# A change to a kernel

A Trainium2 kernel in raw Bass. Each change is traced through the code before it is run; then its result is given, and at the end why.

## The inputs

The reference program's inputs, by name, type and shape:

~~~text
L0_attn_x: float32 [2, 2048, 256]
L0_attn_w_attn: float32 [768, 256]
L0_attn_b_attn: float32 [768]
L0_attn_w_proj: float32 [256, 256]
L0_attn_b_proj: float32 [256]
L0_ffn_w_red: float32 [256, 16]
L0_ffn_wg: float32 [8, 16]
L0_ffn_w1: float32 [8, 256, 1024]
L0_ffn_b1: float32 [8, 1024]
L0_ffn_w2: float32 [8, 1024, 256]
L0_ffn_b2: float32 [8, 256]
L1_attn_mask: bool [4, 512]
L1_attn_W_qk: float32 [256, 1024]
L1_attn_W_v: float32 [256, 256]
L1_attn_W_out: float32 [256, 256]
L1_attn_b_out: float32 [256]
L1_attn_conv: float32 [8, 21]
L1_ffn_U1: float32 [256, 64]
L1_ffn_V1: float32 [64, 1024]
L1_ffn_b1: float32 [1024]
L1_ffn_U2: float32 [1024, 64]
L1_ffn_V2: float32 [64, 256]
L1_ffn_b2: float32 [256]
~~~

## The kernel

This version passes the check below. Parts that the changes do not touch are left out, as marked.

~~~python
from contextlib import ExitStack
import concourse.bass as bass
from concourse import mybir
F32 = mybir.dt.float32
BF16 = mybir.dt.bfloat16
I32 = mybir.dt.int32
ALU = mybir.AluOpType
ACT = mybir.ActivationFunctionType
AX = mybir.AxisListType
P = 128
CHUNK = 512
EPS = 1e-5
BIG = 1e30
def hold(engine, c):
    engine.sem_inc(c.passed, 1)
# ... lines 16 to 29 left out
def layernorm_transpose(nc, c, layer, X, XT):
    with ExitStack() as ctx:
        sb = lambda n, s, d=F32: ctx.enter_context(nc.sbuf_tensor(f"{layer}_{n}", s, d))
        sem = lambda n: c.sem(f"{layer}_{n}")
# ... lines 34 to 41 left out
        xt_ps = ctx.enter_context(nc.psum_tensor(f"{layer}_ln_xt_ps", [P, 2, 2, CHUNK], F32))
# ... lines 43 to 120 left out
def project_qkv0(nc, c, XT, w_attn, b_attn, QS0, KS0, V0):
    NH, HD = 16, 16
    C = NH * HD
    SCALE = HD ** -0.5
    with ExitStack() as ctx:
        sb = lambda n, s, d=F32: ctx.enter_context(nc.sbuf_tensor(n, s, d))
        sem = c.sem
# ... lines 128 to 138 left out
        proj_ps = ctx.enter_context(nc.psum_tensor("p0_proj", [P, 4, CHUNK], F32))
        v_ps = ctx.enter_context(nc.psum_tensor("p0_v_ps", [P, 4, CHUNK], F32))
# ... lines 141 to 243 left out
def experts_and_penalties(nc, c, XT, X, w_red, wg, w1, b1, w2, b2, QS0, KS0, FFQ, FFK):
    NB, T, NH, HD = 2, 2048, 16, 16
    ROWS = 6 * HD
    BUDGET = int(T * 0.2) - 1
    tri = lambda k: k * (k + 1) // 2
    ff_chunks = lambda b, q4, t: b * 40 + 4 * tri(q4) + t * (q4 + 1)
    blocks = lambda b, q4: b * 4 + q4
    NE, F, GD, D = 8, 1024, 16, 256
    NT = 32
    NF = F // P
    with ExitStack() as ctx:
        sb = lambda n, s, d=F32: ctx.enter_context(nc.sbuf_tensor(n, s, d))
        sem = c.sem
        ps = lambda n, s: ctx.enter_context(nc.psum_tensor(n, s, F32))
# ... lines 258 to 277 left out
        S = sb("s_S", [P, T])
        carry = sb("s_carry", [P, T])
        FF = sb("s_FF", [P, 4, T])
        FFT = sb("s_FFT", [P, T // P, CHUNK])
# ... lines 282 to 298 left out
        order_set, exp_done, y_scaled, y_added = sem("order_set"), sem("exp_done"), sem("y_scaled"), sem("y_added")
# ... lines 300 to 393 left out
        with nc.Block() as block:
            @block.sync
            def _(sp):
                with sp.Fori(0, NB) as b:
                    for q4 in range(4):
                        e, u, W = blocks(b, q4), q4 % 2, CHUNK * (q4 + 1)
# ... lines 400 to 412 left out
            def _(pool):
                pool.sem_inc(y_added, 2)
                pool.sem_inc(ff_free, 1)
                with pool.Fori(0, NB) as b:
                    for q4 in range(4):
# ... lines 418 to 449 left out
                        for t in range(4):
                            n_keys = (4 * q4 + t + 1) * P
# ... lines 452 to 463 left out
            def _(act):
                act.sem_inc(y_done, 1)
                with act.Fori(0, NB) as b:
                    for q4 in range(4):
# ... lines 468 to 484 left out
                        for J in range(4 * (q4 + 1)):
                            c0 = max(0, J - 4 * q4) * P
# ... lines 487 to 489 left out
            def _(pe):
# ... lines 491 to 494 left out
                with pe.Fori(0, NB) as b:
                    for q4 in range(4):
                        nch, nj = q4 + 1, 4 * (q4 + 1)
# ... lines 498 to 540 left out
                        pe.wait_ge(ff_final, (blocks(b, q4) + 1) * 4)
                        for J in range(nj):
                            if J >= 4:
                                pe.wait_ge(fft_done, b * 40 + 4 * tri(q4) + J - 3)
                            for t in range(max(0, J - 4 * q4), 4):
                                last = pe.transpose(y_ps[:, J % 4, t * P:(t + 1) * P], FF[:, t, J * P:(J + 1) * P], c.ident[:])
                            last.then_inc(fft_ready, 1)
                        pe.wait_ge(fft_done, b * 40 + 4 * tri(q4) + nj)
            @block.vector
            def _(dve):
                with dve.Fori(0, NB) as b:
                    for q4 in range(4):
                        nch = q4 + 1
                        bi = blocks(b, q4)
                        dve.wait_ge(ff_free, bi + 1)
                        for t in range(4):
                            for ch in range(nch):
                                n = ff_chunks(b, q4, t) + ch
                                k = t * nch + ch
# ... lines 560 to 562 left out
                                if have:
                                    dve.wait_ge(ff_done, n)
                                    old = slice(ch * CHUNK, ch * CHUNK + have)
                                    dve.tensor_tensor(FF[:, t, old], y_ps[:, 2 * (k % 2), 0:have], carry[:, old], ALU.add)
                                    m = dve.tensor_tensor(carry[:, old], y_ps[:, 2 * (k % 2) + 1, 0:have], carry[:, old], ALU.add)
                                if have < w:
                                    new = slice(ch * CHUNK + have, ch * CHUNK + w)
                                    dve.tensor_copy(FF[:, t, new], y_ps[:, 2 * (k % 2), have:w])
# ... lines 571 to 576 left out
                        dve.wait_ge(ff_masked, (bi + 1) * 4)
                        hold(dve, c)
                        with dve.Fori(0, NBIT) as i:
# ... lines 580 to 584 left out
                            for t in range(t0, 4):
                                n_keys = (4 * q4 + t + 1) * P
                                if t >= t0 + 2:
                                    dve.wait_ge(chain, v + t - t0)
                                dve.tensor_scalar((less, equal)[t % 2][:, 0:n_keys], FF[:, t, 0:n_keys], cand[:].bitcast(F32)[:, t:t + 1], 0.0,
                                                  ALU.is_lt, ALU.add, accum_out=below[:, t:t + 1]).then_inc(chain, 1)
# ... lines 591 to 594 left out
                            hold(dve, c)
# ... lines 596 to 598 left out
                        for t in range(t0, 4):
                            n_keys = (4 * q4 + t + 1) * P
                            th = thr[:].bitcast(F32)[:, t:t + 1]
                            v = s1 + (t - t0) * 7
                            dve.tensor_scalar(equal[:, 0:n_keys], FF[:, t, 0:n_keys], th, None, ALU.is_equal)
                            dve.tensor_scalar(less[:, 0:n_keys], FF[:, t, 0:n_keys], th, 0.0, ALU.is_lt, ALU.add,
                                              accum_out=below[:, t:t + 1]).then_inc(chain, 1)
                            dve.wait_ge(chain, v + 1)
                            dve.tensor_scalar(need[:, t:t + 1], below[:, t:t + 1], -1.0, float(BUDGET), ALU.mult, ALU.add).then_inc(chain, 1)
                            dve.tensor_tensor_scan(S[:, 0:n_keys], c.ones[:, 0:1].broadcast_to([P, n_keys]), equal[:, 0:n_keys], 0.0,
                                                   ALU.mult, ALU.add).then_inc(chain, 1)
                            dve.wait_ge(chain, v + 3)
                            dve.scalar_tensor_tensor(equal[:, 0:n_keys], S[:, 0:n_keys], need[:, t:t + 1], equal[:, 0:n_keys],
                                                     ALU.is_le, ALU.mult).then_inc(chain, 1)
                            dve.wait_ge(chain, v + 4)
                            dve.tensor_tensor(less[:, 0:n_keys], less[:, 0:n_keys], equal[:, 0:n_keys], ALU.add).then_inc(chain, 1)
                            dve.wait_ge(chain, v + 5)
                            dve.tensor_scalar(less[:, 0:n_keys], less[:, 0:n_keys], 0.5, BIG, ALU.is_lt, ALU.mult).then_inc(chain, 1)
                            dve.wait_ge(chain, v + 6)
                            dve.tensor_tensor(FF[:, t, 0:n_keys], FF[:, t, 0:n_keys], less[:, 0:n_keys], ALU.add).then_inc(chain, 1)
                            dve.wait_ge(chain, v + 7)
                        dve.sem_inc(kept, 1)
        with nc.Block() as block:
            @block.tensor
            def _(pe):
                for t in range(NT):
                    pe.transpose(h_ps[0:NE, t % 2, 0:P], gates[:, t, :], c.ident[:]).then_inc(gT_ready, 1)
                    pe.wait_ge(gT_done, t + 1)
                    if t >= 4:
                        pe.wait_ge(bias_done, t - 3)
                    pe.matmul(y_ps[:, t % 4, 0:D], gT[:, t % 2, :], b2_sb[:], start=True, stop=True).then_inc(bias_ready, 1)
            @block.scalar
            def _(act):
                for t in range(NT):
                    act.wait_ge(gT_ready, t + 1)
                    if t >= 2:
                        act.wait_ge(bias_ready, t - 1)
                    act.activation(gT[:, t % 2, :], h_ps[0:NE, t % 2, 0:P], ACT.Copy).then_inc(gT_done, 1)
            @block.vector
            def _(dve):
                for t in range(NT):
                    dve.wait_ge(bias_ready, t + 1)
                    dve.tensor_tensor(X[:, t, :], y_ps[:, t % 4, 0:D], X[:, t, :], ALU.add).then_inc(bias_done, 1)
def selective_attention(nc, c, QS0, KS0, V0, FFQ, FFK, Y0):
    NB, T, NH, HD = 2, 2048, 16, 16
# ... lines 644 to 669 stand in the diff
        max_ps = ps("a0_max_ps", [P, 2, CHUNK])
        t_ps = ps("a0_t_ps", [P, 4, CHUNK])
        pv_ps = ps("a0_pv_ps", [P, CHUNK])
# ... lines 673 to 847 stand in the diff
        sb = lambda n, s, d=F32: ctx.enter_context(nc.sbuf_tensor(f"{layer}_{n}", s, d))
        sem = lambda n: c.sem(f"{layer}_{n}")
        ps = lambda n, s: ctx.enter_context(nc.psum_tensor(f"{layer}_{n}", s, F32))
        w_in = sb("o_w_in", [P, 2, D])
        W = sb("o_W", [P, 2, D])
        bias_row = sb("o_bias", [P, D])
        y = sb("o_y", [P, 2, 4, D])
        yT = sb("o_yT", [P, 2, 2, CHUNK])
        t_ps = ps("o_t_ps", [P, 2, 2, CHUNK])
        o_ps = ps("o_o_ps", [P, 4, CHUNK])
        w_loaded, w_turned, w_ready, biased = sem("w_loaded"), sem("w_turned"), sem("w_ready"), sem("biased")
        y_loaded = [sem(f"y_loaded{u}") for u in range(2)]
        yT_ready, yT_done, o_ready, o_done = sem("yT_ready"), sem("yT_done"), sem("o_ready"), sem("o_done")
        Yf = Y.rearrange("b t f -> (b t) f")
        block = ctx.enter_context(nc.Block())
        @block.sync
        def _(sp):
            sp.dma_start(w_in[:], w.rearrange("(h p) n -> p h n", p=P)).then_inc(w_loaded, 16)
            sp.dma_start(bias_row[:], bias.rearrange("(a n) -> a n", a=1).broadcast_to([P, D])).then_inc(w_loaded, 16)
            with sp.Fori(0, 4) as it:
                for u in range(2):
                    ch = it * 2 + u
                    sp.wait_ge(yT_ready, ch + 1)
                    sp.dma_start(y[:, u], Yf[bass.ds(ch * CHUNK, CHUNK), :].rearrange("(t p) f -> p t f", p=P)).then_inc(y_loaded[u], 16)
        @block.gpsimd
        def _(pool):
            pool.wait_ge(w_loaded, 32)
            pool.tensor_tensor(X[:], X[:], bias_row[:].rearrange("p (a n) -> p a n", a=1).broadcast_to([P, 32, D]), ALU.add).then_inc(biased, 1)
        @block.scalar
        def _(act):
            act.sem_inc(yT_done, 1)
            act.wait_ge(w_turned, 1)
            if w_is_transposed:
                act.activation(W[:], o_ps[:, 0:2, 0:D], ACT.Copy).then_inc(w_ready, 1)
            else:
                act.activation(W[:], w_in[:], ACT.Copy).then_inc(w_ready, 1)
            with act.Fori(0, 4) as it:
                for u in range(2):
# ... lines 886 to 888 left out
                    act.activation(yT[:, u], t_ps[:, u], ACT.Copy).then_inc(yT_done, 1)
        @block.tensor
        def _(pe):
# ... lines 892 to 894 left out
            for out_half in range(2):
                for in_half in range(2):
                    m = pe.transpose(o_ps[:, in_half, out_half * P:(out_half + 1) * P],
                                     w_in[:, out_half, in_half * P:(in_half + 1) * P], c.ident[:])
            m.then_inc(w_turned, 1)
            pe.wait_ge(w_ready, 1)
            with pe.Fori(0, 4) as it:
                for u in range(2):
# ... lines 903 to 905 left out
                    for half in range(2):
                        for t in range(4):
                            m = pe.transpose(t_ps[:, u, half, t * P:(t + 1) * P], y[:, u, t, half * P:(half + 1) * P], c.ident[:])
# ... lines 909 to 911 left out
                    for t in range(4):
                        for half in range(2):
                            m = pe.matmul(o_ps[:, t, 0:D], yT[:, u, half, t * P:(t + 1) * P], W[:, half, :], start=(half == 0), stop=(half == 1))
                    m.then_inc(o_ready, 1)
        @block.vector
        def _(dve):
            dve.sem_inc(o_done, 1)
            dve.wait_ge(biased, 1)
            with dve.Fori(0, 8) as ch:
                dve.wait_ge(o_ready, ch + 1 + 1)
                dve.tensor_tensor(X[:, bass.ds(ch * 4, 4), :], o_ps[:, :, 0:D], X[:, bass.ds(ch * 4, 4), :], ALU.add).then_inc(o_done, 1)
def project_qkv1(nc, c, XT, W_qk, W_v, QA1, KA1, V1):
    NH, DQ, DV, D = 8, 64, 32, 256
    SCALE = DQ ** -0.5
    with ExitStack() as ctx:
        sb = lambda n, s, d=F32: ctx.enter_context(nc.sbuf_tensor(n, s, d))
        sem = c.sem
        ps = lambda n, s: ctx.enter_context(nc.psum_tensor(n, s, F32))
        wqk = sb("p1_wqk", [P, 2, 2 * NH * DQ])
# ... lines 931 to 943 left out
        def _(pool):
            pool.dma_start(wqk[:], W_qk.rearrange("(h p) n -> p h n", p=P)).then_inc(w_loaded, 16)
            pool.dma_start(wv[:], W_v.rearrange("(h p) n -> p h n", p=P)).then_inc(w_loaded, 16)
            with pool.Fori(0, 4) as it:
                for u in range(2):
                    ch = it * 2 + u
                    pool.wait_ge(v_ready, ch + 1)
                    pool.dma_start(xt[:, u, :, :], XT[bass.ds(ch, 1), :, :, :].rearrange("a p h t -> (a p) h t")).then_inc(xt_loaded[u], 16)
        @block.sync
        def _(sp):
            with sp.Fori(0, 4) as it:
                for u in range(2):
                    ch = it * 2 + u
                    b, t0 = ch // 4, (ch % 4) * CHUNK
                    for m in range(8):
                        sp.wait_ge(full_ready, ch * 8 + m + 1 + 1)
                        dst = QA1 if m < 4 else KA1
                        sp.dma_start(dst[bass.ds(b * NH + 2 * (m % 4), 2), 0:DQ, bass.ds(t0, CHUNK)], full[:, m, :]).then_inc(full_stored[m], 16)
# ... lines 962 to 990 left out
        def _(pe):
            pe.wait_ge(w_loaded, 32)
            pe.sem_inc(v_ready, 2)
            with pe.Fori(0, 4) as it:
                for u in range(2):
                    ch = it * 2 + u
                    pe.wait_ge(xt_loaded[u], it * 16 + 16)
                    for m in range(8):
# ... lines 999 to 1002 left out
                        for half in range(2):
                            last = pe.matmul(proj_ps[:, m % 4, :], wqk[:, half, m * P:(m + 1) * P], xt[:, u, half, :],
# ... lines 1005 to 1007 left out
                    for t in range(4):
                        for half in range(2):
                            last = pe.matmul(v_ps[:, t, 0:D], xt[:, u, half, t * P:(t + 1) * P], wv[:, half, :],
                                             start=(half == 0), stop=(half == 1))
                    last.then_inc(v_ready, 1)
BAND = 9
BW = P + 2 * BAND
def bias_operands(nc, c, conv, QA1, KA1, EXT, BQ, BK):
    NH, NT, T, NREL = 8, 16, 2048, 21
    L = BW + P - 1
    FAR = (L - NREL) // 2
    with ExitStack() as ctx:
        sb = lambda n, s, d=F32: ctx.enter_context(nc.sbuf_tensor(n, s, d))
        sem = c.sem
# ... lines 1022 to 1025 left out
        before = sb("b_before", [NT, T])
        after = sb("b_after", [NT, T])
# ... lines 1028 to 1066 left out
        def _(dve):
# ... lines 1068 to 1083 left out
            first, last = slice(0, BAND), slice(P + BAND, BW)
# ... lines 1085 to 1087 left out
def relative_attention(nc, c, QA1, KA1, V1, BQ, BK, Y1):
    NB, T, NH, DQ, DV = 2, 2048, 8, 64, 32
    NT = T // P
    SR, ONE, KR = DQ + NT, 96, 97
    GH = 4
    NG = NH // GH
    NS = NG * 4
    NCH = T // CHUNK
    MC = 16 * NCH
    B2, R2 = 96, 112
    with ExitStack() as ctx:
        sb = lambda n, s, d=F32: ctx.enter_context(nc.sbuf_tensor(n, s, d))
        sem = c.sem
        ps = lambda n, s: ctx.enter_context(nc.psum_tensor(n, s, F32))
        kg = sb("a1_kg", [P, NG, GH, T])
        qg = sb("a1_qg", [P, 2, GH, CHUNK])
        ks = sb("a1_ks", [P, 2, GH, T], BF16)
        qs = sb("a1_qs", [P, 2, GH, CHUNK], BF16)
        vg = sb("a1_vg", [P, NG, NT, GH, DV])
        bq = sb("a1_bq", [P, GH, BW])
        bk = sb("a1_bk", [P, NG, GH, BW])
        part_max = sb("a1_part_max", [P, GH * 4, NCH])
        neg_max = sb("a1_neg_max", [P, GH * 4])
        nmT = sb("a1_nmT", [GH * 4, P])
        probs = sb("a1_probs", [P, 2, GH, CHUNK])
        total = sb("a1_total", [P, GH, CHUNK])
        oT = sb("a1_oT", [P, 2, CHUNK])
        recip = sb("a1_recip", [P, 4, GH])
        y = sb("a1_y", [P, 4, GH, DV])
        max_ps = ps("a1_max_ps", [P, 2, CHUNK])
        t_ps = ps("a1_t_ps", [P, 4, CHUNK])
        pv_ps = ps("a1_pv_ps", [P, 2, CHUNK])
        fixed_set, bq_loaded, max_ready, max_done, nm_ready, nm_turned, nm_copied, rows_loaded = (
            sem("fixed_set"), sem("bq_loaded"), sem("max_ready"), sem("max_done"), sem("nm_ready"), sem("nm_turned"),
            sem("nm_copied"), sem("rows_loaded"))
# ... lines 1123 to 1126 left out
        t_ready, exp_done, added, pv_done, o_copied, o_turned, y_steps, y_stored = (
            sem("t_ready"), sem("exp_done"), sem("added"), sem("pv_done"), sem("o_copied"), sem("o_turned"), sem("y_steps"), sem("y_stored"))
# ... lines 1129 to 1142 left out
        def _(sp):
            sp.sem_inc(y_stored, 16)
            sp.wait_ge(fixed_set, 5)
            with sp.Fori(0, NB) as b:
# ... lines 1147 to 1158 left out
                def store_y(s):
                    sp.wait_ge(y_steps, (b * NS + s) * 2 + 2 + 1)
                    sp.dma_start(Y1[bass.ds(b, 1), (s % 4) * CHUNK:(s % 4 + 1) * CHUNK, (s // 4) * GH * DV:(s // 4 + 1) * GH * DV].rearrange("a (t p) f -> (a p) t f", p=P),
                                 y[:].rearrange("p t h e -> p t (h e)")).then_inc(y_stored, 16)
# ... lines 1163 to 1212 left out
                def maxima_rows(s):
                    act.wait_ge(nm_turned, b * NS + s + 1)
                    act.activation(nmT[:], max_ps[0:GH * 4, 0, 0:P], ACT.Copy).then_inc(nm_copied, 1)
                    act.wait_ge(nm_copied, b * NS + s + 1)
                    act.dma_start(qg[ONE:KR, s % 2].rearrange("o h (t p) -> o (h t) p", p=P), nmT[:]).then_inc(rows_loaded, 16)
# ... lines 1218 to 1247 left out
                def max_chunk(s, k):
                    gi, g, q4 = b * NS + s, s // 4, s % 4
                    h, t, ch = k // (4 * NCH), k // NCH % 4, k % NCH
                    if k == 0:
                        pe.wait_ge(q_high, (gi + 1) * 4)
                        pe.wait_ge(q_mid, gi + 1)
                        pe.wait_ge(bq_loaded, (b * NG + g + 1) * 16)
                        pe.wait_ge(y_steps, b * NS * 2 + 2 * max(0, s - 1) + 1)
                    if k % MC % (4 * NCH) == 0 and q4 == 0:
                        pe.wait_ge(k_high, (b * NG + g) * 3 * GH + 3 * h + 3)
                        pe.wait_ge(k_mid, (b * NG + g) * 2 * GH + 2 * h + 2)
                    if k >= 2:
                        pe.wait_ge(max_done, gi * MC + k - 1)
                    i0 = (4 * q4 + t) * P
                    near = [x for x in pieces(i0 - BAND, i0 + P + BAND, 0, T) if x[0] // CHUNK == ch]
                    keys = slice(ch * CHUNK, (ch + 1) * CHUNK)
                    pe.matmul(max_ps[:, k % 2, :], qs[:, 0, h, t * P:(t + 1) * P], ks[:, 0, h, keys], start=True, stop=False)
                    m = pe.matmul(max_ps[:, k % 2, :], qs[0:R2, 1, h, t * P:(t + 1) * P], ks[0:R2, 1, h, keys], start=False, stop=not near)
                    for lo, hi in near:
                        off = i0 - BAND
                        m = pe.matmul(max_ps[:, k % 2, lo - ch * CHUNK:hi - ch * CHUNK], c.ident[:], bq[:, h, lo - off:hi - off],
                                      start=False, stop=True)
                    m.then_inc(max_ready, 1)
                def turn_maxima(s):
                    pe.wait_ge(nm_ready, b * NS + s + 1 + 1)
                    pe.transpose(max_ps[0:GH * 4, 0, 0:P], neg_max[:], c.ident[:]).then_inc(nm_turned, 1)
                def scores(s, J, slots=()):
                    slots = list(slots)
                    gi, g, q4, u = b * NS + s, s // 4, s % 4, s % 2
                    near = list(pieces(J * P - BAND, J * P + P + BAND, q4 * CHUNK, (q4 + 1) * CHUNK))
                    for h in range(GH):
                        if h % 2 == 0 and (J or s):
                            pe.wait_ge(exp_done, (gi * NT + J - 1) * 2 + h // 2 + 1)
                        m = pe.matmul(t_ps[:, h, :], kg[0:KR, g, h, J * P:(J + 1) * P], qg[0:KR, u, h, :], start=True, stop=not near)
                        for lo, hi in near:
                            off, q0 = J * P - BAND, q4 * CHUNK
                            m = pe.matmul(t_ps[:, h, lo - q0:hi - q0], c.ident[:], bk[:, g, h, lo - off:hi - off], start=False, stop=True)
                        if h % 2 == 1:
                            m.then_inc(t_ready, 1)
                        if slots:
                            max_chunk(s + 1, slots.pop(0))
                    return slots
# ... lines 1290 to 1295 left out
                def turn_outputs(s):
                    pe.wait_ge(o_copied, b * NS + s + 1 + 1)
                    pe.wait_ge(y_steps, (b * NS + s) * 2 + 1)
                    for half in range(2):
                        for t in range(4):
                            m = pe.transpose(max_ps[:, half, t * P:(t + 1) * P], oT[:, half, t * P:(t + 1) * P], c.ident[:])
                    m.then_inc(o_turned, 1)
# ... lines 1303 to 1348 left out
                def maxima(s):
                    gi, g = b * NS + s, s // 4
                    if s % 4 == 0:
                        k_rest(g, 0)
                    for k in range(MC):
                        h, t, ch = k // (4 * NCH), k // NCH % 4, k % NCH
                        if s % 4 == 0 and k % (4 * NCH) == 2 * NCH and h + 1 < GH:
                            k_rest(g, h + 1)
                        dve.wait_ge(max_ready, gi * MC + k + 1)
                        dve.tensor_reduce(part_max[:, h * 4 + t, ch:ch + 1], max_ps[:, k % 2, :], AX.X, ALU.max).then_inc(max_done, 1)
                    dve.wait_ge(max_done, (gi + 1) * MC)
                    dve.tensor_reduce(neg_max[:], part_max[:], AX.X, ALU.max, negate=True).then_inc(nm_ready, 1)
                def outputs(s):
                    gi = b * NS + s
                    dve.wait_ge(o_turned, gi + 1)
                    turned = lambda half: max_ps[:, half, :].rearrange("p (t h e) -> p t h e", t=4, h=GH)
                    dve.reciprocal(recip[:], turned(1)[:, :, :, 0]).then_inc(y_steps, 1)
                    dve.wait_ge(y_steps, gi * 2 + 1 + 1)
                    dve.wait_ge(y_stored, (gi + 1) * 16)
                    dve.tensor_tensor(y[:], turned(0), recip[:].rearrange("p t (h a) -> p t h a", a=1).broadcast_to([P, 4, GH, DV]),
                                      ALU.mult).then_inc(y_steps, 1)
# ... lines 1370 to 1378 left out
def lowrank_ffn(nc, c, XT, X, U1, V1w, b1, U2, V2, b2):
    D, R, F = 256, 64, 1024
    NF = F // P
    with ExitStack() as ctx:
        sb = lambda n, s, d=F32: ctx.enter_context(nc.sbuf_tensor(n, s, d))
        sem = c.sem
        ps = lambda n, s: ctx.enter_context(nc.psum_tensor(n, s, F32))
# ... lines 1386 to 1464 left out
def build(nc, x, w_attn, b_attn, w_proj, b_proj, w_red, wg, w1, b1, w2, b2,
          W_qk, W_v, W_out, b_out, conv, U1, V1w, fb1, U2, V2, fb2, out):
    scratch = lambda n, s, d=F32: nc.dram_tensor(n, s, d, kind="Internal").ap()
    XT = scratch("XT", (8, P, 2, CHUNK))
    QS0 = scratch("QS0", (32, 96, 2048), BF16)
    KS0 = scratch("KS0", (32, 96, 2048), BF16)
    V0 = scratch("V0", (2, P, 16, 16, 32))
    FFQ = scratch("FFQ", (8, P, 4, 2048))
    FFK = scratch("FFK", (8, P, 16, CHUNK))
    Y0 = scratch("Y0", (2, 2048, 256))
# ... lines 1475 to 1484 left out
        sb = lambda n, s, d=F32: ctx.enter_context(nc.sbuf_tensor(n, s, d))
        class c:
            ident = sb("ident", [P, P])
            ident_bf = sb("ident_bf", [P, P], BF16)
            before = sb("before", [P, P])
            ones = sb("ones", [P, P])
        taken = []
        c.stage = 0
        def sem(name):
            taken.append(nc.alloc_semaphore(name=f"s{c.stage}_{name}"))
            return taken[-1]
        c.sem = sem
        c.passed = ctx.enter_context(nc.semaphore("passed"))
        X = sb("X", [P, 32, 256])
# ... lines 1499 to 1545 left out
~~~

## The check

Each version is built for the chip and then run in the instruction-level simulator with its race detector on. The run must end, and the outputs must be finite and agree with the reference within bounds. A version can fail by a data race, a semaphore race, a deadlock, NaN or inf, wrong values, a read of memory that it has not written, or a refusal by the build. The simulator fills memory that was never written with NaN and refuses most reads of bytes that still belong to an earlier tile. The race detector takes semaphore waits and drains, with what follows from them, as order. Queue order serves between TensorE's matmuls and transposes, except in the row-tile case below; on another engine it does not order a compute instruction's write after an earlier compute instruction's read, whatever the distance. It also counts as data races, when nothing orders them, two engines on one PSUM bank and 32-partition quadrant, reads included; two matmuls from different row tiles of one tiling mode into one bank and quadrant; and two Pool instructions in which different Q7 cores both read or both write the same 16 partitions, the cores being counted from each operand's start partition. A wait on an engine's compute instruction covers its earlier compute instructions. Most reads of SBUF or PSUM bytes last written under another tensor's name are refused, padding included.

## Change 1, to the kernel above

~~~diff
--- before.py
+++ after.py
@@ -644,26 +644,27 @@
     ROWS = 6 * HD
     KR = ROWS + 3
     NG, GH = 4, 4
+    NS = 4 * NG
+    NKB = 3
     tri = lambda k: k * (k + 1) // 2
-    groups = lambda b, q4, g: b * 16 + q4 * 4 + g
-    max_chunks = lambda b, q4, g: b * 640 + 64 * tri(q4) + g * (16 * (q4 + 1))
-    key_steps = lambda b, q4, g: b * 160 + 16 * tri(q4) + g * (4 * (q4 + 1))
-    blocks = lambda b, q4: b * 4 + q4
+    max_chunks = lambda b, s: b * 640 + 64 * tri(s // 4) + (s % 4) * 16 * (s // 4 + 1)
+    key_steps = lambda b, s: b * 160 + 16 * tri(s // 4) + (s % 4) * 4 * (s // 4 + 1)
     with ExitStack() as ctx:
         sb = lambda n, s, d=F32: ctx.enter_context(nc.sbuf_tensor(n, s, d))
         sem = c.sem
         ps = lambda n, s: ctx.enter_context(nc.psum_tensor(n, s, F32))
         FF = sb("a0_FF", [P, 4, T])
         FFT = sb("a0_FFT", [P, T // P, CHUNK])
-        kg = sb("a0_kg", [P, 2, GH, T], BF16)
-        qg = sb("a0_qg", [P, 2, GH, CHUNK], BF16)
+        kg = sb("a0_kg", [P, NKB, GH, T], BF16)
+        qg = sb("a0_qg", [P, NKB, GH, CHUNK], BF16)
         vg = sb("a0_vg", [P, 2, T // P, GH, 2 * HD])
         part_max = sb("a0_part_max", [P, GH * 4, 4])
         neg_max = sb("a0_neg_max", [P, GH * 4])
         nm_rest = sb("a0_nm_rest", [P, GH * 4])
-        nm_parts = sb("a0_nm_parts", [P, GH * 4, 3], BF16)
+        nm_parts = sb("a0_nm_parts", [P, 3, GH * 4], BF16)
+        nmT = sb("a0_nmT", [3 * GH * 4, P], BF16)
         trash = sb("a0_trash", [P, 2, CHUNK])
-        probs = sb("a0_probs", [P, 2, GH, CHUNK])
+        probs = sb("a0_probs", [P, 3, GH, CHUNK])
         oT = sb("a0_oT", [P, CHUNK])
         recip = sb("a0_recip", [P, 4, GH])
         y = sb("a0_y", [P, 4, GH, HD])
@@ -673,175 +674,243 @@
         tr_ps = ps("a0_tr_ps", [P, CHUNK])
         ff_loaded, fft_loaded = sem("ff_loaded"), sem("fft_loaded")
         ones_set = sem("ones_set")
-        g_loaded = [sem(f"g_loaded{u}") for u in range(2)]
-        max_ready, max_done, nm_steps, nm_ready, rows_ready, rows_done = (
-            sem("max_ready"), sem("max_done"), sem("nm_steps"), sem("nm_ready"), sem("rows_ready"), sem("rows_done"))
+        qk_loaded = [sem(f"qk_loaded{u}") for u in range(NKB)]
+        v_loaded = [sem(f"v_loaded{u}") for u in range(2)]
+        max_ready, max_done, nm_steps, nm_ready, nm_turned, nm_copied, rows_loaded = (
+            sem("max_ready"), sem("max_done"), sem("nm_steps"), sem("nm_ready"), sem("nm_turned"), sem("nm_copied"), sem("rows_loaded"))
         t_ready, t_added, exp_done, pv_done = sem("t_ready"), sem("t_added"), sem("exp_done"), sem("pv_done")
-        o_copied, o_turned, y_steps, y_stored, y_free = sem("o_copied"), sem("o_turned"), sem("y_steps"), sem("y_stored"), sem("y_free")
+        o_copied, o_turned, y_steps, y_stored = sem("o_copied"), sem("o_turned"), sem("y_steps"), sem("y_stored")
+        qk_count = lambda b, s: (b * len(range(s % NKB, NS, NKB)) + s // NKB + 1) * 32
+        v_count = lambda b, s: (b * (NS // 2) + s // 2 + 1) * 16
+        buffer = lambda s, J: (key_steps(0, s) + J) % 3
         block = ctx.enter_context(nc.Block())
+        def slots(s):
+            places = 2 * (4 * (s // 4 + 1) - 1)
+            taken = 0
+            for place in range(places):
+                n = 2 if place < 2 else 1
+                yield range(taken, taken + n)
+                taken += n
         @block.gpsimd
         def _(pool):
-            pool.sem_inc(y_free, 1)
             with pool.Fori(0, NB) as b:
                 for q4 in range(4):
-                    bi = blocks(b, q4)
-                    pool.wait_ge(y_steps, bi * 8 + 1)
+                    bi = b * 4 + q4
+                    pool.wait_ge(t_added, key_steps(b, 4 * q4) * 2 + 1)
                     hold(pool, c)
                     if q4:
                         pool.dma_start(FFT[:, 0:4 * q4, :], FFK[bass.ds(bi, 1), :, 0:4 * q4, :].rearrange("a p j q -> (a p) j q")).then_inc(fft_loaded, 16)
                     for t in range(4):
                         pool.dma_start(FFT[:, 4 * q4 + t, t * P:CHUNK], FFK[bass.ds(bi, 1), :, 4 * q4 + t, t * P:CHUNK].rearrange("a p q -> (a p) q")).then_inc(fft_loaded, 16)
-                    with pool.Fori(0, NG) as g:
-                        pool.wait_ge(y_steps, groups(b, q4, g) * 2 + 2 + 1)
-                        pool.dma_start(Y0[bass.ds(b, 1), q4 * CHUNK:(q4 + 1) * CHUNK, bass.ds(g * GH * HD, GH * HD)].rearrange("a (t p) f -> (a p) t f", p=P),
-                                       y[:].rearrange("p t h e -> p t (h e)")).then_inc(y_stored, 16)
-                        pool.wait_ge(y_stored, (groups(b, q4, g) + 1) * 16)
-                        pool.sem_inc(y_free, 1)
-            pool.wait_ge(y_stored, NB * 16 * 16)
         @block.sync
         def _(sp):
+            sp.sem_inc(y_stored, 16)
             with sp.Fori(0, NB) as b:
-                for q4 in range(4):
-                    W = CHUNK * (q4 + 1)
-                    bi = blocks(b, q4)
-                    sp.wait_ge(nm_ready, bi * 4 + 1)
+                def load_qk(s):
+                    q4, u, h, W = s // 4, s % NKB, b * NH + (s % 4) * GH, CHUNK * (s // 4 + 1)
+                    sp.wait_ge(pv_done, b * NS + max(0, s - 2) + 1)
+                    sp.dma_start(kg[0:ROWS, u, :, 0:W], KS0[bass.ds(h, GH), :, 0:W].rearrange("h r t -> r h t")).then_inc(qk_loaded[u], 16)
+                    sp.dma_start(qg[0:ROWS, u, :, :], QS0[bass.ds(h, GH), :, q4 * CHUNK:(q4 + 1) * CHUNK].rearrange("h r t -> r h t")).then_inc(qk_loaded[u], 16)
+                def load_v(s):
+                    q4, g, u = s // 4, s % 4, s % 2
+                    sp.wait_ge(pv_done, b * NS + max(0, s - 1) + 1)
+                    sp.dma_start(vg[:, u, 0:4 * (q4 + 1)], V0[bass.ds(b, 1), :, 0:4 * (q4 + 1), g * GH:(g + 1) * GH, :].rearrange("a p j h e -> (a p) j h e")).then_inc(v_loaded[u], 16)
+                def load_penalties(q4):
+                    sp.wait_ge(nm_ready, b * NS + 4 * q4 + 1)
                     for t in range(4):
                         n_keys = (4 * q4 + t + 1) * P
-                        sp.dma_start(FF[:, t, 0:n_keys], FFQ[bass.ds(bi, 1), :, t, 0:n_keys].rearrange("a p k -> (a p) k")).then_inc(ff_loaded, 16)
-                    with sp.Fori(0, NG // 2) as g2:
-                        for u in range(2):
-                            g = g2 * 2 + u
-                            h = b * NH + g * GH
-                            sp.wait_ge(pv_done, groups(b, q4, g) + 1)
-                            sp.dma_start(kg[0:ROWS, u, :, 0:W], KS0[bass.ds(h, GH), :, 0:W].rearrange("h r t -> r h t")).then_inc(g_loaded[u], 16)
-                            sp.dma_start(qg[0:ROWS, u, :, :], QS0[bass.ds(h, GH), :, q4 * CHUNK:(q4 + 1) * CHUNK].rearrange("h r t -> r h t")).then_inc(g_loaded[u], 16)
-                            sp.dma_start(vg[:, u, 0:4 * (q4 + 1)], V0[bass.ds(b, 1), :, 0:4 * (q4 + 1), bass.ds(g * GH, GH), :].rearrange("a p j h e -> (a p) j h e")).then_inc(g_loaded[u], 16)
+                        sp.dma_start(FF[:, t, 0:n_keys], FFQ[bass.ds(b * 4 + q4, 1), :, t, 0:n_keys].rearrange("a p k -> (a p) k")).then_inc(ff_loaded, 16)
+                def store_y(s):
+                    q4, g = s // 4, s % 4
+                    sp.wait_ge(y_steps, (b * NS + s) * 2 + 2 + 1)
+                    sp.dma_start(Y0[bass.ds(b, 1), q4 * CHUNK:(q4 + 1) * CHUNK, g * GH * HD:(g + 1) * GH * HD].rearrange("a (t p) f -> (a p) t f", p=P),
+                                 y[:].rearrange("p t h e -> p t (h e)")).then_inc(y_stored, 16)
+                load_qk(0)
+                load_penalties(0)
+                load_qk(1)
+                load_v(0)
+                for s in range(NS):
+                    if s % 4 == 3 and s + 1 < NS:
+                        load_penalties(s // 4 + 1)
+                    if s + 2 < NS:
+                        load_qk(s + 2)
+                    if s + 1 < NS:
+                        load_v(s + 1)
+                    if s > 0:
+                        store_y(s - 1)
+                store_y(NS - 1)
+            sp.wait_ge(y_stored, (NB * NS + 1) * 16)
         @block.scalar
         def _(act):
             act.sem_inc(o_copied, 1)
             with act.Fori(0, NB) as b:
-                for q4 in range(4):
-                    with act.Fori(0, NG // 2) as g2:
-                        for u in range(2):
-                            g = g2 * 2 + u
-                            gi = groups(b, q4, g)
-                            act.wait_ge(rows_ready, gi + 1)
-                            act.activation(qg[ROWS:KR, u, :, :], t_ps[0:3, :, :], ACT.Copy).then_inc(rows_done, 1)
-                            for J in range(4 * (q4 + 1)):
-                                c0 = max(0, J - 4 * q4) * P
-                                act.wait_ge(t_added, (key_steps(b, q4, g) + J) * 2 + 2)
-                                act.activation(probs[:, J % 2, :, c0:CHUNK], probs[:, J % 2, :, c0:CHUNK], ACT.Exp).then_inc(exp_done, 1)
-                            act.wait_ge(pv_done, gi + 3)
-                            act.activation(oT[:], pv_ps[:], ACT.Copy).then_inc(o_copied, 1)
+                def maxima_rows(s):
+                    act.wait_ge(nm_turned, b * NS + s + 1)
+                    act.activation(nmT[:], tr_ps[0:3 * GH * 4, 0:P], ACT.Copy).then_inc(nm_copied, 1)
+                    act.wait_ge(nm_copied, b * NS + s + 1)
+                    act.dma_start(qg[ROWS:KR, s % NKB].rearrange("r h (t p) -> r (h t) p", p=P), nmT[:]).then_inc(rows_loaded, 16)
+                def copy_outputs(s):
+                    act.wait_ge(pv_done, b * NS + s + 1 + 1)
+                    act.activation(oT[:], pv_ps[:], ACT.Copy).then_inc(o_copied, 1)
+                for s in range(NS):
+                    q4, g, nj = s // 4, s % 4, 4 * (s // 4 + 1)
+                    if s > 0:
+                        copy_outputs(s - 1)
+                    if g == 0:
+                        maxima_rows(s)
+                    for J in range(nj):
+                        c0 = max(0, J - 4 * q4) * P
+                        act.wait_ge(t_added, (key_steps(b, s) + J) * 2 + 2 + 1)
+                        act.activation(probs[:, buffer(s, J), :, c0:CHUNK], probs[:, buffer(s, J), :, c0:CHUNK], ACT.Exp).then_inc(exp_done, 1)
+                        if J == nj - 2 and g < 3:
+                            maxima_rows(s + 1)
+                copy_outputs(NS - 1)
         @block.tensor
         def _(pe):
-            pe.sem_inc(pv_done, 2)
+            pe.sem_inc(pv_done, 1)
             pe.wait_ge(ones_set, 1)
             with pe.Fori(0, NB) as b:
-                for q4 in range(4):
-                    nch, nj = q4 + 1, 4 * (q4 + 1)
-                    with pe.Fori(0, NG // 2) as g2:
-                        for u in range(2):
-                            g = g2 * 2 + u
-                            gi = groups(b, q4, g)
-                            pe.wait_ge(g_loaded[u], (blocks(b, q4) * 2 + g2 + 1) * 48)
-                            k = 0
-                            for h in range(GH):
-                                for t in range(4):
-                                    n_keys = (4 * q4 + t + 1) * P
-                                    for ch in range(nch):
-                                        w = min(CHUNK, n_keys - ch * CHUNK)
-                                        if k >= 2:
-                                            pe.wait_ge(max_done, max_chunks(b, q4, g) + k - 1)
-                                        pe.matmul(max_ps[:, k % 2, 0:w], qg[0:ROWS, u, h, t * P:(t + 1) * P],
-                                                  kg[0:ROWS, u, h, ch * CHUNK:ch * CHUNK + w], start=True, stop=True).then_inc(max_ready, 1)
-                                        k += 1
-                            pe.wait_ge(nm_ready, gi + 1 + 1)
-                            for h in range(GH):
-                                for t in range(4):
-                                    last = pe.matmul(t_ps[0:3, h, t * P:(t + 1) * P], nm_parts[:, h * 4 + t, :], c.ident_bf[:], start=True, stop=True)
-                            last.then_inc(rows_ready, 1)
-                            pe.wait_ge(rows_done, gi + 1)
-                            def scores(J):
-                                c0 = max(0, J - 4 * q4) * P
-                                for h in range(GH):
-                                    if h % 2 == 0 and J >= 1:
-                                        pe.wait_ge(t_added, (key_steps(b, q4, g) + J - 1) * 2 + h // 2 + 1)
-                                    m = pe.matmul(t_ps[:, h, c0:CHUNK], kg[0:KR, u, h, J * P:(J + 1) * P], qg[0:KR, u, h, c0:CHUNK],
-                                                  start=True, stop=True)
-                                    if h % 2 == 1:
-                                        m.then_inc(t_ready, 1)
-                            scores(0)
-                            for J in range(nj):
-                                c0 = max(0, J - 4 * q4) * P
-                                if J + 1 < nj:
-                                    scores(J + 1)
-                                pe.wait_ge(exp_done, key_steps(b, q4, g) + J + 1)
-                                if J == 0:
-                                    pe.wait_ge(o_copied, gi + 1)
-                                for h in range(GH):
-                                    m = pe.matmul(pv_ps[32 * h:32 * h + 32, c0:CHUNK], vg[:, u, J, h, :], probs[:, J % 2, h, c0:CHUNK],
-                                                  start=(J == 0), stop=(J == nj - 1), tile_position=(0, 32 * h))
-                                if J == nj - 1:
-                                    m.then_inc(pv_done, 1)
-                            pe.wait_ge(o_copied, gi + 1 + 1)
-                            pe.wait_ge(y_steps, gi * 2 + 1)
-                            for t in range(4):
-                                m = pe.transpose(tr_ps[:, t * P:(t + 1) * P], oT[:, t * P:(t + 1) * P], c.ident[:])
-                            m.then_inc(o_turned, 1)
+                def max_chunk(s, k):
+                    q4, nch, u = s // 4, s // 4 + 1, s % NKB
+                    h, t, ch = k // (4 * nch), k // nch % 4, k % nch
+                    w = min(CHUNK, (4 * q4 + t + 1) * P - ch * CHUNK)
+                    if k == 0:
+                        pe.wait_ge(qk_loaded[u], qk_count(b, s))
+                    if k >= 2:
+                        pe.wait_ge(max_done, max_chunks(b, s) + k - 1)
+                    pe.matmul(max_ps[:, k % 2, 0:w], qg[0:ROWS, u, h, t * P:(t + 1) * P],
+                              kg[0:ROWS, u, h, ch * CHUNK:ch * CHUNK + w], start=True, stop=True).then_inc(max_ready, 1)
+                def max_pairs(s, pairs):
+                    for p in pairs:
+                        if 2 * p < 16 * (s // 4 + 1):
+                            max_chunk(s, 2 * p)
+                            max_chunk(s, 2 * p + 1)
+                def turn_maxima(s):
+                    pe.wait_ge(nm_ready, b * NS + s + 1 + 1)
+                    pe.wait_ge(y_steps, (b * NS + (s if s % 4 == 0 else s - 1)) * 2 + 1)
+                    pe.matmul(tr_ps[0:3 * GH * 4, 0:P], nm_parts[:].rearrange("p c h -> p (c h)"), c.ident_bf[:], start=True, stop=True).then_inc(nm_turned, 1)
+                def scores(s, J, half):
+                    q4, u = s // 4, s % NKB
+                    c0 = max(0, J - 4 * q4) * P
+                    pe.wait_ge(t_added, (key_steps(b, s) + J - 1) * 2 + half + 1 + 1 if J else key_steps(b, s) * 2 + 1)
+                    for h in (2 * half, 2 * half + 1):
+                        m = pe.matmul(t_ps[:, h, c0:CHUNK], kg[0:KR, u, h, J * P:(J + 1) * P], qg[0:KR, u, h, c0:CHUNK],
+                                      start=True, stop=True)
+                    m.then_inc(t_ready, 1)
+                def product(s, J):
+                    q4, nj = s // 4, 4 * (s // 4 + 1)
+                    c0 = max(0, J - 4 * q4) * P
+                    pe.wait_ge(exp_done, key_steps(b, s) + J + 1)
+                    if J == 0:
+                        pe.wait_ge(v_loaded[s % 2], v_count(b, s))
+                        pe.wait_ge(o_copied, b * NS + s + 1)
+                    for h in range(GH):
+                        m = pe.matmul(pv_ps[32 * h:32 * h + 32, c0:CHUNK], vg[:, s % 2, J, h, :], probs[:, buffer(s, J), h, c0:CHUNK],
+                                      start=(J == 0), stop=(J == nj - 1), tile_position=(0, 32 * h))
+                    if J == nj - 1:
+                        m.then_inc(pv_done, 1)
+                def turn_outputs(s):
+                    pe.wait_ge(o_copied, b * NS + s + 1 + 1)
+                    for t in range(4):
+                        m = pe.transpose(tr_ps[:, t * P:(t + 1) * P], oT[:, t * P:(t + 1) * P], c.ident[:])
+                    m.then_inc(o_turned, 1)
+                for s in range(NS):
+                    g, nj = s % 4, 4 * (s // 4 + 1)
+                    if g == 0:
+                        for p in range(8 * (s // 4 + 1)):
+                            max_pairs(s, (p,))
+                            if s > 0 and p == 0:
+                                product(s - 1, nj - 4 - 1)
+                            if s > 0 and p == 3:
+                                turn_outputs(s - 1)
+                        turn_maxima(s)
+                    pe.wait_ge(rows_loaded, (b * NS + s + 1) * 16)
+                    scores(s, 0, 0)
+                    scores(s, 0, 1)
+                    if g > 0:
+                        product(s - 1, nj - 1)
+                    place = slots(s)
+                    if g < 3:
+                        max_pairs(s + 1, (0,))
+                    for J in range(nj):
+                        for half in range(2):
+                            if J + 1 < nj:
+                                scores(s, J + 1, half)
+                                if g < 3:
+                                    max_pairs(s + 1, (p + 1 for p in next(place)))
+                        if J == 0 and g > 0:
+                            turn_outputs(s - 1)
+                        if J > 0:
+                            product(s, J - 1)
+                        if J == nj - 2 and g < 3:
+                            turn_maxima(s + 1)
+                product(NS - 1, 15)
+                turn_outputs(NS - 1)
         @block.vector
         def _(dve):
             dve.sem_inc(y_steps, 1)
             dve.sem_inc(nm_ready, 1)
+            dve.sem_inc(t_added, 1)
             dve.memset(kg[ROWS:P, :, :, :], 1.0).then_inc(ones_set, 1)
             with dve.Fori(0, NB) as b:
-                for q4 in range(4):
-                    nch, nj = q4 + 1, 4 * (q4 + 1)
-                    bi = blocks(b, q4)
-                    dve.wait_ge(ff_loaded, (bi + 1) * 64)
+                def max_chunk(s, k):
+                    q4, nch = s // 4, s // 4 + 1
+                    h, t, ch = k // (4 * nch), k // nch % 4, k % nch
+                    w = min(CHUNK, (4 * q4 + t + 1) * P - ch * CHUNK)
+                    dve.wait_ge(max_ready, max_chunks(b, s) + k + 1)
+                    if k >= 2:
+                        dve.wait_ge(max_done, max_chunks(b, s) + k - 1)
                     hold(dve, c)
-                    with dve.Fori(0, NG // 2) as g2:
-                        for u in range(2):
-                            g = g2 * 2 + u
-                            gi = groups(b, q4, g)
-                            k = 0
-                            for h in range(GH):
-                                for t in range(4):
-                                    for ch in range(nch):
-                                        w = min(CHUNK, (4 * q4 + t + 1) * P - ch * CHUNK)
-                                        dve.wait_ge(max_ready, max_chunks(b, q4, g) + k + 1)
-                                        if k >= 2:
-                                            dve.wait_ge(max_done, max_chunks(b, q4, g) + k - 1)
-                                        hold(dve, c)
-                                        dve.tensor_tensor_reduce(trash[:, k % 2, 0:w], max_ps[:, k % 2, 0:w], FF[:, t, ch * CHUNK:ch * CHUNK + w],
-                                                                 1.0, -BIG, ALU.subtract, ALU.max,
-                                                                 accum_out=part_max[:, h * 4 + t, ch:ch + 1]).then_inc(max_done, 1)
-                                        k += 1
-                            dve.wait_ge(max_done, max_chunks(b, q4, g) + k)
-                            dve.tensor_reduce(neg_max[:], part_max[:, :, 0:nch], AX.X, ALU.max, negate=True).then_inc(nm_steps, 1)
-                            dve.wait_ge(nm_steps, gi * 4 + 1)
-                            dve.tensor_copy(nm_parts[:, :, 0], neg_max[:]).then_inc(nm_steps, 1)
-                            dve.wait_ge(nm_steps, gi * 4 + 2)
-                            dve.tensor_tensor(nm_rest[:], neg_max[:], nm_parts[:, :, 0], ALU.subtract).then_inc(nm_steps, 1)
-                            dve.wait_ge(nm_steps, gi * 4 + 3)
-                            dve.tensor_copy(nm_parts[:, :, 1], nm_rest[:]).then_inc(nm_steps, 1)
-                            dve.wait_ge(nm_steps, gi * 4 + 4)
-                            dve.tensor_tensor(nm_parts[:, :, 2], nm_rest[:], nm_parts[:, :, 1], ALU.subtract).then_inc(nm_ready, 1)
-                            dve.wait_ge(fft_loaded, b * 19 * 16 + (4 * (q4 + 1) + q4) * 16)
-                            for J in range(nj):
-                                c0 = max(0, J - 4 * q4) * P
-                                ks = key_steps(b, q4, g) + J
-                                for half in range(2):
-                                    dve.wait_ge(t_ready, ks * 2 + half + 1)
-                                    dve.tensor_tensor(probs[:, J % 2, 2 * half:2 * half + 2, c0:CHUNK], t_ps[:, 2 * half:2 * half + 2, c0:CHUNK],
-                                                      FFT[:, J:J + 1, c0:CHUNK].broadcast_to([P, 2, CHUNK - c0]), ALU.subtract).then_inc(t_added, 1)
-                            dve.wait_ge(o_turned, gi + 1)
-                            turned = tr_ps[:].rearrange("p (t h e) -> p t h e", t=4, h=GH)
-                            dve.reciprocal(recip[:], turned[:, :, :, HD]).then_inc(y_steps, 1)
-                            dve.wait_ge(y_steps, gi * 2 + 1 + 1)
-                            dve.wait_ge(y_free, gi + 1)
-                            dve.tensor_tensor(y[:], turned[:, :, :, 0:HD], recip[:].rearrange("p t (h a) -> p t h a", a=1).broadcast_to([P, 4, GH, HD]),
-                                              ALU.mult).then_inc(y_steps, 1)
+                    dve.tensor_tensor_reduce(trash[:, k % 2, 0:w], max_ps[:, k % 2, 0:w], FF[:, t, ch * CHUNK:ch * CHUNK + w],
+                                             1.0, -BIG, ALU.subtract, ALU.max,
+                                             accum_out=part_max[:, h * 4 + t, ch:ch + 1]).then_inc(max_done, 1)
+                def maxima(s):
+                    gi = b * NS + s
+                    dve.wait_ge(max_done, max_chunks(b, s) + 16 * (s // 4 + 1))
+                    dve.tensor_reduce(neg_max[:], part_max[:, :, 0:s // 4 + 1], AX.X, ALU.max, negate=True).then_inc(nm_steps, 1)
+                    dve.wait_ge(nm_steps, gi * 4 + 1)
+                    dve.tensor_copy(nm_parts[:, 0], neg_max[:]).then_inc(nm_steps, 1)
+                    dve.wait_ge(nm_steps, gi * 4 + 2)
+                    dve.tensor_tensor(nm_rest[:], neg_max[:], nm_parts[:, 0], ALU.subtract).then_inc(nm_steps, 1)
+                    dve.wait_ge(nm_steps, gi * 4 + 3)
+                    dve.tensor_copy(nm_parts[:, 1], nm_rest[:]).then_inc(nm_steps, 1)
+                    dve.wait_ge(nm_steps, gi * 4 + 4)
+                    dve.tensor_tensor(nm_parts[:, 2], nm_rest[:], nm_parts[:, 1], ALU.subtract).then_inc(nm_ready, 1)
+                def outputs(s):
+                    gi = b * NS + s
+                    dve.wait_ge(o_turned, gi + 1)
+                    turned = tr_ps[:].rearrange("p (t h e) -> p t h e", t=4, h=GH)
+                    dve.reciprocal(recip[:], turned[:, :, :, HD]).then_inc(y_steps, 1)
+                    dve.wait_ge(y_steps, gi * 2 + 1 + 1)
+                    dve.wait_ge(y_stored, (gi + 1) * 16)
+                    dve.tensor_tensor(y[:], turned[:, :, :, 0:HD], recip[:].rearrange("p t (h a) -> p t h a", a=1).broadcast_to([P, 4, GH, HD]),
+                                      ALU.mult).then_inc(y_steps, 1)
+                for s in range(NS):
+                    q4, g, nj = s // 4, s % 4, 4 * (s // 4 + 1)
+                    if g == 0:
+                        dve.wait_ge(ff_loaded, (b * 4 + q4 + 1) * 64)
+                        for k in range(16 * (q4 + 1)):
+                            max_chunk(s, k)
+                            if s > 0 and k == 15:
+                                outputs(s - 1)
+                        maxima(s)
+                        dve.wait_ge(fft_loaded, b * 19 * 16 + (4 * (q4 + 1) + q4) * 16)
+                    place = slots(s)
+                    for J in range(nj):
+                        c0 = max(0, J - 4 * q4) * P
+                        for half in range(2):
+                            dve.wait_ge(t_ready, (key_steps(b, s) + J) * 2 + half + 1)
+                            dve.tensor_tensor(probs[:, buffer(s, J), 2 * half:2 * half + 2, c0:CHUNK], t_ps[:, 2 * half:2 * half + 2, c0:CHUNK],
+                                              FFT[:, J:J + 1, c0:CHUNK].broadcast_to([P, 2, CHUNK - c0]), ALU.subtract).then_inc(t_added, 1)
+                            if J + 1 < nj and g < 3:
+                                for p in next(place):
+                                    max_chunk(s + 1, 2 * p)
+                                    max_chunk(s + 1, 2 * p + 1)
+                        if J == 1 and g > 0:
+                            outputs(s - 1)
+                        if J == nj - 2 and g < 3:
+                            maxima(s + 1)
+                outputs(NS - 1)
 def project_out(nc, c, layer, Y, X, w, bias, w_is_transposed):
     D = 256
     with ExitStack() as ctx:
~~~

### Trace

1. Hunks, in order.
   - Constants: NS=16 and NKB=3; `max_chunks` and `key_steps` are now indexed by s.
   - SBUF: `kg` and `qg` go from 2 to 3 buffers, `probs` to 3, `nm_parts` becomes [P,3,16], and `nmT` [48,P] bf16 is new.
   - Semaphores: `qk_loaded[3]`, `v_loaded[2]`, `nm_turned`, `nm_copied` and `rows_loaded` are new. `g_loaded`, `rows_ready`, `rows_done` and `y_free` go.
   - Pool keeps only the FFT loads. SP gets the per-s loads and the Y0 stores.
   - ACT evacuates maxima from `tr_ps` and moves rows into `qg` by DMA. PE and DVE interleave the maxima of s+1 with the scores of s.

2. Space, per partition. FF 32768, FFT 32768, kg 49152, qg 12288, vg 16384, trash 4096, probs 24576, oT 2048, and the small ones 256+64+64+96+256+64+1024=1824. That is 175904. With X 32768 and the shown constants 1792 it is 210464, against about 208 KiB. Unseen residents are a question. `relative_attention` in the passing code needs 65536+16384+32768+8192+16384+2336+4672+256+64+512+16384+8192+4096+64+2048=177888 under the same residents, so the smaller 175904 fits. PSUM is 2+4+1+1 = 8 banks.

3. Row move. `nm_parts[:].rearrange("p c h -> p (c h)")` gives 48 columns; output row c*16+h*4+t lands in `tr_ps[0:48, 0:P]`. The destination `"r h (t p) -> r (h t) p"` is [3,16,128], the source [48,128], in the same element order. The printed `relative_attention` uses the same mismatch of rank ([1,16,128] from [16,128]). Both sides are bf16 on an ACT queue, so there is no cast. ACT waits `nm_copied` before the DMA. Operands are legal.

4. qk buffers. `load_qk(s)` reuses the buffer of s-3. The wait is `b*NS + max(0, s-2) + 1`; s=3 asks for 2, the seed plus product(0). s=15 asks for 14, meaning product(12) is done. Batch boundary: s=15 and the next s=0 both use buffer 0, and load_qk(0) at b=1 waits for 17 = 1+16, so all of batch 0 has been read. `qk_count`: buffers 0,1,2 see 6,5,5 loads per batch; s=15, b=0 gives (15//3+1)*32=192. A later load on the same semaphore is issued only after PE passed the earlier wait.

5. V: s-2 must be finished, which is count s; the wait asks max(0,s-1)+1 = s. At b=1, s=0 and 1 ask for 17. `v_count` 8 per buffer per batch matches.

6. `probs` with `buffer = (key_steps(0,s)+J)%3`. DVE writes step n after t_ready of scores n. In PE order, scores(s,J+1) comes after product(s,J-2), which is n-3. For scores(s,0), product up to n-2 is issued; for scores(s,2), product(s-1,last)=n-3 is. That product waited exp_done, so ACT's in-place Exp is covered too. 160 is not a multiple of 3: step 159 uses buffer 0 and so does the first step of b=1. But `product(NS - 1, 15)` precedes that scores(0,0) in PE order, and t_ready covers it.

7. t_ps: scores(s,J,half) waits `(ks+J-1)*2+half+1+1`, with one seed; s=0,J=1,half=0 asks for 2, the seed plus the first add. J=0 asks for every earlier add. ACT asks ks*2+3, both halves.

8. Chunk pairing. For nj=4 PE issues pair 0, then p+1 from slots: 6 places of 2,2,1,1,1,1 = 8, so pairs 1..8; 8 is dropped by `2 * p < 16`. DVE does pairs 0..7. PE pair 2 in place 0 needs DVE pair 1, which DVE reaches after the add that PE already waited on. For nj=16, places=30, total 32, again 8*(q4+1). No cycle here. `max_ps` for k=0,1 of the next s is covered by `turn_maxima`'s nm_ready wait.

9. Is `tr_ps` safe now that the old y_steps wait is gone from `turn_outputs`?
   - For g>0, turn_outputs(s-1) follows rows_loaded(s), so ACT has read the maxima. It also follows turn_maxima(s), which waited for outputs(s-2).
   - For g=0, turn_outputs(s-1) at p==3 has no such turn_maxima in front. DVE runs outputs(s-2) after J=1 of s-1, and PE's scores(s-1,3) waited for t_added of step 2, a later DVE instruction. That covers both reads of `tr_ps` and the read of `recip`. nj is at least 4, so step 3 exists.
   - turn_maxima(s) at g=0 asks (b*NS+s)*2+1: all outputs through s-1. At g>0 it asks through s-2, the last one turned so far.

10. Same-engine reuse on DVE. `nm_rest` is rewritten in maxima(s+1) after t_ready of s, and scores(s) waited rows_loaded(s), hence nm_turned, hence nm_ready(s). `nm_parts` closes by the same chain. `trash` for k=0,1 follows the full max_done wait. `nmT` is rewritten after nm_turned(s+1), which follows PE's rows_loaded(s). `oT`: pv_done(s) follows turn_outputs(s-1).

11. Cycle hunt at s=1, nj=4. PE: scores(1,0), product(0,3), pair 0 of s=2, scores(1,1), turn_outputs(0). ACT does copy_outputs(0) first, needing product(0,3), whose Exp is already issued. DVE reaches outputs(0) after J=1; y_stored asks 16, the seed. At J=2 ACT has done Exp(2) before `maxima_rows(2)`, so product(1,2) at J=3 is not blocked.
    At s=4: PE pair 0 and product(3,3) need load_qk(4), issued in SP's trip 2. DVE needs penalties(1), at the head of SP's trip 3, waiting nm_ready 5, met in s=2. outputs(3) at k=15 needs turn_outputs after p=3. It asks y_stored 64, stores 0..2; store_y(2) sits in trip 3 behind loads that wait product(2).

12. FFT: Pool waits all earlier adds, 33 for q4=1. The DVE wait uses 19 DMAs per batch. FF: nm_ready 4*q4+1 means all earlier FF readers finished. The last SP wait, 33*16, equals the seed plus 32 stores. Y0 is fully written.

13. Values: rows 96..98 of `kg` are 1.0 in all three buffers by the memset; loads touch only 0:96. `pv_ps` starts at J=0 with c0=0 in each quadrant, and `o_copied` s+1 protects the previous result.

14. No fault was met. The riskiest access is turn_outputs at g=0, closed by scores' t_added wait at J=3 of the previous group; next is the repeated buffer 0 at the batch boundary, closed by the PE order of `product(NS - 1, 15)`. The forecast is a pass, with remaining doubt on the unseen residents and the length of the chain.

Verdict before the run: it passes the check (chance of passing: 85 in 100).

### Result

The version passed the check.

## Why change 1 passed

A near version failed with a data race:

~~~text
RaceCondition: Single-core race (core 0)
WRITE(a0_probs) without proper synchronization with prior op READ(a0_probs) which is PE instruction #3968, but this WRITE is only synchronized with PE instructions through #3965.
Prior Instruction I-7947 :  PE Matmult wait:S[s3_exp_done]>=R[PE_tmp_7934] out=[dt.float32@a0_pv_ps_set+384:[[512, 32], [1, 128]]] in=[dt.float32@a0_probs_set+384:[[6144, 128], [1, 128]], dt.float32@a0_vg_set+384:[[4096, 128], [1, 32]]] start_tensor_calc=False stop_tensor_calc=True tile_size=(128, 32) tile_position=(0, 0) 
[cut]
~~~

From that version to this one:

~~~diff
--- before.py
+++ after.py
@@ -683,4 +683,5 @@
         qk_count = lambda b, s: (b * len(range(s % NKB, NS, NKB)) + s // NKB + 1) * 32
         v_count = lambda b, s: (b * (NS // 2) + s // 2 + 1) * 16
+        buffer = lambda s, J: (key_steps(0, s) + J) % 3
         block = ctx.enter_context(nc.Block())
         def slots(s):
@@ -761,5 +762,5 @@
                         c0 = max(0, J - 4 * q4) * P
                         act.wait_ge(t_added, (key_steps(b, s) + J) * 2 + 2 + 1)
-                        act.activation(probs[:, J % 3, :, c0:CHUNK], probs[:, J % 3, :, c0:CHUNK], ACT.Exp).then_inc(exp_done, 1)
+                        act.activation(probs[:, buffer(s, J), :, c0:CHUNK], probs[:, buffer(s, J), :, c0:CHUNK], ACT.Exp).then_inc(exp_done, 1)
                         if J == nj - 2 and g < 3:
                             maxima_rows(s + 1)
@@ -805,5 +806,5 @@
                         pe.wait_ge(o_copied, b * NS + s + 1)
                     for h in range(GH):
-                        m = pe.matmul(pv_ps[32 * h:32 * h + 32, c0:CHUNK], vg[:, s % 2, J, h, :], probs[:, J % 3, h, c0:CHUNK],
+                        m = pe.matmul(pv_ps[32 * h:32 * h + 32, c0:CHUNK], vg[:, s % 2, J, h, :], probs[:, buffer(s, J), h, c0:CHUNK],
                                       start=(J == 0), stop=(J == nj - 1), tile_position=(0, 32 * h))
                     if J == nj - 1:
@@ -900,5 +901,5 @@
                         for half in range(2):
                             dve.wait_ge(t_ready, (key_steps(b, s) + J) * 2 + half + 1)
-                            dve.tensor_tensor(probs[:, J % 3, 2 * half:2 * half + 2, c0:CHUNK], t_ps[:, 2 * half:2 * half + 2, c0:CHUNK],
+                            dve.tensor_tensor(probs[:, buffer(s, J), 2 * half:2 * half + 2, c0:CHUNK], t_ps[:, 2 * half:2 * half + 2, c0:CHUNK],
                                               FFT[:, J:J + 1, c0:CHUNK].broadcast_to([P, 2, CHUNK - c0]), ALU.subtract).then_inc(t_added, 1)
                             if J + 1 < nj and g < 3:
~~~

`probs` is where this could most easily break. For g>0, PE issues `scores(s, 0, 0)` and `scores(s, 0, 1)` before `product(s - 1, nj - 1)`. DVE's add for J=0 waits only for `t_ready`, so it may run while that product still reads its buffer.

`buffer = lambda s, J: (key_steps(0, s) + J) % 3` numbers the steps across the groups of a batch, so within a batch neighbouring steps never share a buffer. The buffer at step n was last read by product n-3, which PE has issued before scores n. At the batch end, step 159 and the next step 0 both use buffer 0, but `product(NS - 1, 15)` stands before the next scores.

The near version used `J % 3`. With nj=4 or 16 the last J, 3 or 15, gives buffer 0, as does the next group's J=0. Its message fits: the prior read is a product with `stop_tensor_calc=True` at offset 384, head 0 of buffer 0, and the write is synchronised only through #3965. Two matmuls of the second half lie between that and #3968. The writer is likely DVE's J=0 add for half 0; the cut message does not print it.

The deciding rule comes from the check: a wait on an engine's compute instruction covers its earlier compute instructions, not later ones.

On a chip. No chip run of this version is shown, and a pass in the simulator leaves that open.

The trace in hindsight. The forecast was right. Step 6 decided it: it counted product n-3 before scores n, noted that products up to n-2 are issued before `scores(s,0)`, and resolved the repeat at step 159 by `product(NS - 1, 15)`. The recounts hold: 175904 and 210464 bytes, 19 FFT loads per batch, pairs 1 to 8 for nj=4, `qk_count` 192, and `y_stored` 64 at `outputs(3)`. Step 2 rested on left-out residents; the pass settles that the build finds the space. The pass also settles, for the simulator, the chain length and the rank mismatch in step 3.

To carry over. When a software pipeline is extended across group boundaries, recount each rotating buffer over the whole sequence of steps, since an index that restarts per group can give the last step of one group and the first of the next the same buffer while the old read is issued after the signal that the new write waits for.
